# A change to a kernel

A Trainium2 kernel in raw Bass. Each change is traced through the code before it is run; then its result is given, and at the end why.

## The inputs

From the reference program:

~~~python
kernel_name = 'mk_prb_d1_jaxref_r8_9037d1'
_drawn_inputs = setup_inputs
def setup_inputs(seed: int=0):
    np.random.seed(seed)
    _w = jnp.asarray
    def _L0_attn_setup():
        import jax, jax.numpy as jnp
        import numpy as np
        EMBED_DIM = 128
        NUM_HEADS = 16
        HEAD_DIM = EMBED_DIM // NUM_HEADS
        BATCH = 2
        SEQ = 256
        NEG_INF = float('-inf')
        key = jax.random.key(seed)
        k1, k2, k3, k4, k5 = jax.random.split(key, 5)
        return {'query': jax.random.normal(k1, (BATCH, SEQ, EMBED_DIM), dtype=jnp.float32), 'key': jax.random.normal(k2, (BATCH, SEQ, EMBED_DIM), dtype=jnp.float32), 'value': jax.random.normal(k3, (BATCH, SEQ, EMBED_DIM), dtype=jnp.float32), 'in_proj_weight': jax.random.normal(k4, (3 * EMBED_DIM, EMBED_DIM), dtype=jnp.float32) * (1.0 / np.sqrt(EMBED_DIM)), 'out_proj_weight': jax.random.normal(k5, (EMBED_DIM, EMBED_DIM), dtype=jnp.float32) * (1.0 / np.sqrt(EMBED_DIM))}
    _L0_attn_in = _L0_attn_setup()
    def _L0_ffn_setup():
        import jax, jax.numpy as jnp
        import numpy as np
        H, I, E_ROUTED, TOP_K = (128, 352, 7, 2)
        B, S = (4, 256)
        def _expert(h, g, u, d):
            return jnp.einsum('...i,hi->...h', jax.nn.silu(h @ g.T) * (h @ u.T), d)
        key = jax.random.key(seed)
        ks = jax.random.split(key, 10)
        sc = 0.02
        return {'x': jax.random.normal(ks[0], (B, S, H), dtype=jnp.float32), 'sg': jax.random.normal(ks[1], (I, H), dtype=jnp.float32) * sc, 'su': jax.random.normal(ks[2], (I, H), dtype=jnp.float32) * sc, 'sd': jax.random.normal(ks[3], (H, I), dtype=jnp.float32) * sc, 'rg': jax.random.normal(ks[4], (E_ROUTED, I, H), dtype=jnp.float32) * sc, 'ru': jax.random.normal(ks[5], (E_ROUTED, I, H), dtype=jnp.float32) * sc, 'rd': jax.random.normal(ks[6], (E_ROUTED, H, I), dtype=jnp.float32) * sc, 'wr': jax.random.normal(ks[7], (E_ROUTED, H), dtype=jnp.float32) * sc, 'rb': jnp.zeros((E_ROUTED,), dtype=jnp.float32)}
    _L0_ffn_in = _L0_ffn_setup()
    _d = {'L0_attn_query': _L0_attn_in['query'], 'L0_attn_key': _L0_attn_in['key'], 'L0_attn_value': _L0_attn_in['value'], 'L0_attn_in_proj_weight': _L0_attn_in['in_proj_weight'], 'L0_attn_out_proj_weight': _L0_attn_in['out_proj_weight'], 'L0_ffn_sg': _L0_ffn_in['sg'], 'L0_ffn_su': _L0_ffn_in['su'], 'L0_ffn_sd': _L0_ffn_in['sd'], 'L0_ffn_rg': _L0_ffn_in['rg'], 'L0_ffn_ru': _L0_ffn_in['ru'], 'L0_ffn_rd': _L0_ffn_in['rd'], 'L0_ffn_wr': _L0_ffn_in['wr'], 'L0_ffn_rb': _L0_ffn_in['rb']}
    _x0 = _d['L0_attn_query']
    _d['L0_attn_query'] = jax.random.normal(jax.random.fold_in(jax.random.key(seed), 1), (16, 256, 128), dtype=_x0.dtype)
    del _x0
    return _d
def setup_inputs(seed=0):
    import zlib
    import numpy as np
    out = dict(_drawn_inputs(seed))
    spreads = {'L0_ffn_rb': (0.0, 0.8)}
    factors = {'L0_ffn_sg': 5.812,
     'L0_ffn_su': 5.644,
     'L0_ffn_sd': 5.678,
     'L0_ffn_rg': 8.0,
     'L0_ffn_ru': 8.0,
     'L0_ffn_rd': 8.0,
     'L0_ffn_wr': 8.0}
    for name, (base, spread) in spreads.items():
        noise = np.random.default_rng([zlib.crc32(name.encode()), seed]).standard_normal(out[name].shape)
        drawn = base * np.exp(spread * noise) if base else spread * noise
        out[name] = jnp.asarray(drawn.astype(out[name].dtype))
    for name, factor in factors.items():
        out[name] = (out[name] * factor).astype(out[name].dtype)
    return out
~~~

## The kernel

This version passes the check below.

~~~python
from contextlib import ExitStack
import numpy as np
import concourse.bass as bass
from concourse import mybir
F32 = mybir.dt.float32
F32R = mybir.dt.float32r
BF16 = mybir.dt.bfloat16
ALU = mybir.AluOpType
ACT = mybir.ActivationFunctionType
AX = mybir.AxisListType
NB, SEQ, EMB = 16, 256, 128
HEADS, HD = 16, 8
QUADS = 4
NQ = NB * QUADS
TILES = NB * SEQ // 128
TPC = 4
CH = TPC * 128
NC = TILES // TPC
EXP, INNER = 8, 352
ROUTED = EXP - 1
TPX = EXP * 3
ROWS = [128, 128, INNER - 256]
WE = 2 * INNER + 3 * 128
PIECE = EXP * WE // NB
N_PREP = 17
NEG = -1e30
SCALE = float(HD) ** -0.5
EPS = 1e-5
C_ID, C_MASK, C_COL, C_SEL = 0, 128, 256, 260
C_ALL = C_SEL + ROUTED * 128
S_IN, S_OUT, S_R, S_ALL = 0, 384, 512, 520
def constants():
    c = np.zeros((128, C_ALL), np.float32)
    p = np.arange(128)
    c[:, C_ID:C_ID + 128] = np.eye(128)
    c[:, C_MASK:C_MASK + 128] = np.where(p[:, None] >= p[None, :], 0.0, NEG)
    part = p % 32 // HD
    c[:, C_COL] = np.where(part == 1, -1.0, 0.0)
    c[:, C_COL + 1] = np.where(part == 2, -1.0, 0.0)
    c[(p % 32 == 24) | (p % 32 == 25), C_COL + 1] = 1.0
    c[(p % 32 == 24) | (p % 32 == 25), C_COL + 2] = 1.0
    for r in range(ROUTED):
        c[r, C_SEL + 128 * r:C_SEL + 128 * r + 128] = 1.0
        c[8 + r, C_SEL + 128 * r:C_SEL + 128 * r + 128] = 1.0
    return c
def build(nc, x_d, small_d, rb_d, w_d, const_d, out_d):
    with ExitStack() as ctx:
        def sb(name, shape, dt=F32):
            return ctx.enter_context(nc.sbuf_tensor("sb_" + name, shape, dt))
        def sem(name):
            return ctx.enter_context(nc.semaphore(name))
        x_sb = sb("x_sb", [128, TILES, 128])
        xh_all = sb("xh_all", [128, NB * SEQ], F32R)
        xl_all = sb("xl_all", [128, NB * SEQ], F32R)
        o_all = sb("o_all", [128, NB * SEQ])
        wh_all = sb("wh_all", [128, EXP * WE], F32R)
        wl_all = sb("wl_all", [128, EXP * WE], F32R)
        const = sb("const", [128, C_SEL])
        ident_r = sb("ident_r", [128, 128], F32R)
        small = sb("small", [128, S_ALL])
        small_h = sb("small_h", [128, S_ALL], F32R)
        small_l = sb("small_l", [128, S_ALL], F32R)
        sel_r = sb("sel_r", [16, ROUTED * 128], F32R)
        rb = sb("rb", [128, 8])
        logit = sb("logit", [128, 8, TILES])
        whl = sb("whl", [128, TILES, 16])
        ident = const[:, C_ID:C_ID + 128]
        work = sb("work", [128, 5120])
        ring = sb("ring", [128, 3072], F32R)
        P = [work[:, 1536 * k:1536 * k + 1536] for k in range(2)]
        sel_in = work[0:16, 0:ROUTED * 128]
        v_sb = work[:, 3072:4096].rearrange("p (s h c) -> p s h c", s=2, h=HEADS)
        q4 = [ring[:, 256 * k:256 * k + 256] for k in range(4)]
        q4b = [ring[:, 1024 + 256 * k:1280 + 256 * k] for k in range(2)]
        k4 = [ring[:, 1536 + 256 * k:1792 + 256 * k] for k in range(2)]
        xh = ring[:, 2048:2304]
        xl = ring[:, 2304:2560]
        kz = [sb(f"kz{k}", [128, 4, 256], F32R) for k in range(2)]
        mexp = [sb(f"mexp{k}", [128, 2, 128], F32R) for k in range(2)]
        negm = sb("negm", [128, 2, 4])
        hi4 = sb("hi4", [128, 512], F32R)
        ot = sb("ot", [128, 256])
        on = sb("on", [128, 2, 128])
        rden = sb("rden", [128, 2, 4])
        xn = sb("xn", [128, 2, 128])
        wqk_h = sb("wqk_h", [128, 2, QUADS, 128], F32R)
        wqk_l = sb("wqk_l", [128, 2, QUADS, 128], F32R)
        mask_b = sb("mask_b", [128, 128], BF16)
        ident_b = sb("ident_b", [128, 128], BF16)
        stats = sb("stats", [128, TILES, 6])
        mv = sb("mv", [128, TILES, 2])
        rstd = sb("rstd", [128, TILES])
        std = sb("std", [128, TILES])
        eps = sb("eps", [128, 1])
        stage = sb("stage", [128, PIECE])
        s_b = [work[:, 512 * k:512 * k + 512] for k in range(2)]
        hf = [work[:, 1024 + 512 * k:1536 + 512 * k] for k in range(2)]
        wb = [work[:, 2048 + 512 * k:2560 + 512 * k] for k in range(2)]
        acc = work[:, 3072:3584]
        yt = work[:, 3584:4096]
        ob = work[:, 4096:4608].rearrange("p (t e) -> p t e", t=TPC)
        hh = [ring[:, 1024 * k:1024 * k + 512] for k in range(3)]
        hl = [ring[:, 1024 * k + 512:1024 * k + 1024] for k in range(3)]
        oh, ol = [kz[0][:, 2 * k:2 * k + 2, :].rearrange("p a b -> p (a b)") for k in range(2)]
        wst = sb("wst", [128, TPC, 16])
        wtc = kz[1][0:16, 0:2, :].rearrange("p a b -> p (a b)")
        r_a, r_b, r_c, r_s = [work[:, 3072 + 256 * k:3328 + 256 * k].rearrange("p (e t) -> p e t", t=TILES)
                              for k in range(4)]
        ps = ctx.enter_context(nc.psum_tensor("ps", [128, 8, 512], F32))
        S0, J, X = ps[:, 0, :], ps[:, 6, :], ps[:, 7, :]
        S1 = ps[:, 1:3, :]
        T0 = ps[:, 3:5, :].rearrange("p b c -> p (b c)")
        T1 = ps[:, 5, :]
        G, U, Y = [ps[:, 0, :], ps[:, 1, :]], [ps[:, 2, :], ps[:, 3, :]], [ps[:, 4, :], ps[:, 5, :]]
        WB, FT = ps[:, 6, :], ps[:, 7, :]
        s_in = [sem(f"s_in{k}") for k in range(4)]
        s_cst = sem("s_cst")
        s_prep = sem("s_prep")
        s_std = sem("s_std")
        s_ms = sem("s_ms")
        names = ("proj hi q4 k4 S1 S0 maxa maxb mhi mx Mt q4b ST0 ST1 ea eb sel PV OT T rc nm "
                 "xn xT xh xl V va lg tT oT wcp wsp wld "
                 "var G U s mul hh hlP hlD dn B wbc yr acc0 add ohc olc wc wT wtc F ob out rt rx turnP turnS")
        s = {n: sem("s_" + n) for n in names.split()}
        s_kz = [sem(f"s_kz{k}") for k in range(2)]
        s_xp = sem("s_xp")
        w_v = w_d
        x_v = x_d.rearrange("b (s p) e -> p (b s) e", p=128)
        out_v = out_d.rearrange("b (s p) e -> p (b s) e", p=128)
        def steps(eng, body, groups, per, ahead, behind):
            total = groups * per
            last = groups - (1 if ahead else 0)
            def peeled(a, z):
                for n in range(a, z):
                    body(n // per, n % per, lambda off, n=n: 0 <= n + off < total)
            peeled(-ahead, per)
            with eng.Fori(1, last) as g:
                for k in range(per):
                    body(g, k, lambda off: True)
            peeled(last * per, total + behind)
        def pass_a(eng, body):
            steps(eng, body, NB, QUADS, 4, 2)
        def pass_b(eng, body):
            steps(eng, body, NC, TPX, 0, 6)
        def at(b, j, off):
            bb, jj = b + (j + off) // 4, (j + off) % 4
            return bb, jj, bb * 4 + (jj + 1)
        def kz_done(b, j, off):
            bb, jj, _ = at(b, j, off)
            return bb * 128 + 64 * (jj // 2 + 1)
        def batches(b, j, ok):
            if isinstance(b, int):
                return 0 <= b - 1 < NB, 0 <= b < NB, 0 <= b + 1 < NB
            return True, True, True
        def tl(c, u, off):
            v = (u + off) % TPX
            return c + (u + off) // TPX, v // 3, v % 3, v
        def split_ready(eng, c, u, off):
            cc, e, i, _ = tl(c, u, off)
            if i == 0:
                eng.wait_ge(s["hlP"], cc * EXP + (e + 1))
            else:
                eng.wait_ge(s["hlD"], cc * (2 * EXP) + (2 * e + i))
        block = ctx.enter_context(nc.Block())
        @block.sync
        def _(sp):
            sp.dma_start(const[:, :], const_d[:, 0:C_SEL]).then_inc(s_cst, 16)
            sp.dma_start(sel_in, const_d[0:16, C_SEL:C_ALL]).then_inc(s_cst, 16)
            sp.dma_start(small[:, :], small_d).then_inc(s_cst, 16)
            sp.dma_start(rb[:, :], rb_d.partition_broadcast(128)).then_inc(s_cst, 16)
            for k in range(4):
                sp.dma_start(x_sb[:, 8 * k:8 * k + 8, :], x_v[:, 8 * k:8 * k + 8, :]).then_inc(s_in[k], 16)
            def body(b, j, ok):
                if ok(2):
                    _, j2, m = at(b, j, 2)
                    sp.wait_ge(s["k4"], m)
                    sp.sem_inc(s["turnS"], 1)
                    if ok(0):
                        sp.wait_ge(s["ST1"], at(b, j, 0)[2])
                    else:
                        sp.wait_ge(s_ms, 2)
                    for h in range(4):
                        sp.dma_start(kz[j2 % 2][32 * h:32 * h + 32, h, :].bitcast(F32),
                                     k4[j2 % 2][32 * h:32 * h + 32, :].bitcast(F32)).then_inc(s_kz[j2 % 2], 16)
                _, _, nxt = batches(b, j, ok)
                if j == 2 and nxt:
                    sp.wait_ge(s["xh"], b + 2)
                    sp.wait_ge(s["xl"], b + 2)
                    sp.dma_start(xh_all[:, bass.ds((b + 1) * 256, 256)].bitcast(F32), xh.bitcast(F32)).then_inc(s_xp, 16)
                    sp.dma_start(xl_all[:, bass.ds((b + 1) * 256, 256)].bitcast(F32), xl.bitcast(F32)).then_inc(s_xp, 16)
                if j == 0 and batches(b, j, ok)[1]:
                    if not isinstance(b, int) or b > 0:
                        sp.wait_ge(s["wsp"], b)
                    sp.dma_start(stage[:, :], w_v[:, bass.ds(b * PIECE, PIECE)]).then_inc(s["wld"], 16)
            pass_a(sp, body)
            sp.sem_inc(s["out"], 16)
            def out_chunk(c):
                sp.wait_ge(s["ob"], c + 2)
                sp.dma_start(out_v[:, bass.ds(c * TPC, TPC), :], ob).then_inc(s["out"], 16)
                sp.wait_ge(s["out"], c * 16 + 32)
                sp.sem_inc(s["turnS"], 1)
            with sp.Fori(0, NC) as c:
                out_chunk(c)
        @block.gpsimd
        def _(pool):
            pool.memset(kz[0][:, :, :].bitcast(F32), 0.0).then_inc(s_ms, 1)
            pool.memset(kz[1][:, :, :].bitcast(F32), 0.0).then_inc(s_ms, 1)
            pool.memset(mexp[0][:, :, :].bitcast(F32), 0.0).then_inc(s_ms, 1)
            pool.memset(mexp[1][:, :, :].bitcast(F32), 0.0).then_inc(s_ms, 1)
            pool.memset(v_sb[:, :, :, :], 0.0).then_inc(s_ms, 1)
            pool.wait_ge(s_ms, 5)
            pool.memset(v_sb[:, :, :, HD:HD + 1], 1.0).then_inc(s_ms, 1)
            pool.memset(whl[:, :, :], 0.0).then_inc(s_ms, 1)
            def body(b, j, ok):
                if ok(0):
                    _, j0, m = at(b, j, 0)
                    for ev, o in (("ea", P[j0 % 2][:, 0:1024].rearrange("p (h q) -> p h q", h=4)[:, :, 0:128]),
                                  ("eb", P[j0 % 2][:, 1024:1536].rearrange("p (h q) -> p h q", h=4))):
                        pool.wait_ge(s[ev], m)
                        pool.sem_inc(s["turnP"], 1)
                        pool.affine_select(out=o, in_=o, compare_op=ALU.is_ge, fill=0.0, base=0,
                                           pattern=[[0, 4], [1, 128]], channel_multiplier=-1)\
                            .then_inc(s["sel"], 1)
                if j == 2 and batches(b, j, ok)[1]:
                    pool.wait_ge(s["wld"], b * 16 + 16)
                    cols = bass.ds(b * PIECE, PIECE)
                    pool.tensor_copy(wh_all[:, cols], stage[:, :]).then_inc(s["wcp"], 1)
                    pool.wait_ge(s["wcp"], b + 1)
                    pool.tensor_tensor(wl_all[:, cols], stage[:, :], wh_all[:, cols].bitcast(F32),
                                       ALU.subtract).then_inc(s["wsp"], 1)
            pass_a(pool, body)
            def tile(c, u, ok):
                t = c * TPX + u
                if ok(-1) and tl(c, u, -1)[2] == 0:
                    _, _, i, v = tl(c, u, -1)
                    r = ROWS[i]
                    pool.wait_ge(s["hh"], t)
                    pool.tensor_tensor(hl[v % 3][0:r, :], hf[v % 2][0:r, :], hh[v % 3][0:r, :].bitcast(F32),
                                       ALU.subtract).then_inc(s["hlP"], 1)
                if ok(-3) and u % 3 == 2:
                    cc, e, _, _ = tl(c, u, -3)
                    if e >= 1:
                        pool.wait_ge(s["yr"], cc * EXP + (e + 1))
                        pool.tensor_tensor(acc, acc, yt, ALU.add).then_inc(s["add"], 1)
            pass_b(pool, tile)
        @block.scalar
        def _(act):
            act.wait_ge(s["var"], 2)
            act.activation(std[:, :], mv[:, :, 1], ACT.Sqrt, bias=eps[:, 0:1]).then_inc(s_std, 1)
            def body(b, j, ok):
                prev, cur, nxt = batches(b, j, ok)
                if j == 1 and prev:
                    act.wait_ge(s["tT"], b)
                    act.activation(o_all[:, bass.ds((b - 1) * 256, 256)], X[:, 256:512], ACT.Copy)\
                        .then_inc(s["oT"], 1)
                if j == 1 and nxt:
                    act.wait_ge(s["xT"], b + 2)
                    if not isinstance(b, int) or b >= 0:
                        act.wait_ge(s_xp, b * 32 + 32)
                    act.activation(xh, J[:, 0:256], ACT.Copy).then_inc(s["xh"], 1)
                if ok(0):
                    _, j0, m = at(b, j, 0)
                    act.wait_ge(s["ST0"], m)
                    if ok(-2):
                        act.wait_ge(s["PV"], at(b, j, -2)[2])
                    act.activation(P[j0 % 2][:, 0:1024], T0, ACT.Exp, scale=SCALE).then_inc(s["ea"], 1)
                    act.wait_ge(s["ST1"], m)
                    act.activation(P[j0 % 2][:, 1024:1536], T1, ACT.Exp, scale=SCALE).then_inc(s["eb"], 1)
                if ok(-1):
                    _, _, m = at(b, j, -1)
                    act.wait_ge(s["PV"], m)
                    if ok(-2):
                        act.wait_ge(s["T"], at(b, j, -2)[2])
                    act.activation(ot[:, :], X[:, 0:256], ACT.Copy).then_inc(s["OT"], 1)
                if j == 0 and cur:
                    act.wait_ge(s["lg"], b + 1)
                    if not isinstance(b, int) or b > 0:
                        act.wait_ge(s["PV"], at(b, j, -1)[2])
                    else:
                        act.wait_ge(s_ms, 6)
                    act.activation(v_sb[:, :, :, 0:HD],
                                   J[:, 0:256].rearrange("p (s h d) -> p s h d", s=2, h=HEADS), ACT.Copy)\
                        .then_inc(s["va"], 1)
                if ok(3):
                    _, _, m = at(b, j, 3)
                    act.wait_ge(s["proj"], m)
                    if ok(2) :
                        act.wait_ge(s["k4"], at(b, j, 2)[2])
                    act.activation(hi4[:, 0:256], J[:, 0:256], ACT.Copy).then_inc(s["hi"], 1)
                    act.activation(hi4[:, 256:512], J[:, 256:512], ACT.Identity,
                                   bias=const[:, C_COL + 2:C_COL + 3]).then_inc(s["hi"], 1)
            pass_a(act, body)
            act.wait_ge(s["rt"], 3)
            act.activation(r_a[:, 0:7, :], r_b[:, 0:7, :], ACT.Exp).then_inc(s["rx"], 1)
            def tile(c, u, ok):
                t = c * TPX + u
                e, i = u // 3, u % 3
                if ok(0) and u == 0:
                    if ok(-TPX):
                        act.wait_ge(s["dn"], (c - 1) * TPX + 1)
                    act.activation(oh, o_all[:, bass.ds(c * CH, CH)], ACT.Copy).then_inc(s["ohc"], 1)
                if ok(0):
                    r = ROWS[i]
                    act.wait_ge(s["G"], t + 1)
                    if ok(-2):
                        act.wait_ge(s["mul"], t - 1)
                    act.activation(s_b[u % 2][0:r, :], G[u % 2][0:r, :], ACT.Silu).then_inc(s["s"], 1)
                if ok(-1):
                    v = tl(c, u, -1)[3]
                    r = ROWS[v % 3]
                    act.wait_ge(s["mul"], t)
                    if ok(-4):
                        act.wait_ge(s["dn"], t - 3)
                    act.activation(hh[v % 3][0:r, :], hf[v % 2][0:r, :], ACT.Copy).then_inc(s["hh"], 1)
                if ok(0) and u == 2:
                    act.wait_ge(s["wT"], c + 1)
                    act.activation(wtc, FT[0:16, :], ACT.Copy).then_inc(s["wtc"], 1)
                if ok(0) and e >= 1 and i == 1:
                    act.wait_ge(s["B"], c * ROUTED + e)
                    if e > 1 or ok(-TPX):
                        act.wait_ge(s["yr"], c * EXP + (e - 1))
                    act.activation(wb[e % 2], WB, ACT.Copy).then_inc(s["wbc"], 1)
            pass_b(act, tile)
        @block.tensor
        def _(pe):
            def mm3(out, wh, wl, xh_, xl_, start, stop):
                pe.matmul(out, wh, xh_, start=start, stop=False, skip_group_check=True)
                pe.matmul(out, wh, xl_, start=False, stop=False, skip_group_check=True)
                return pe.matmul(out, wl, xh_, start=False, stop=stop, skip_group_check=True)
            pe.wait_ge(s_prep, N_PREP)
            pe.wait_ge(s_ms, 4)
            def body(b, j, ok):
                prev, cur, nxt = batches(b, j, ok)
                if j == 1 and prev:
                    pe.wait_ge(s["nm"], b * 4)
                    for t in range(2):
                        last = pe.transpose(X[:, 256 + 128 * t:384 + 128 * t], on[:, t, :], ident)
                    last.then_inc(s["tT"], 1)
                if ok(1):
                    _, j1, m = at(b, j, 1)
                    pe.wait_ge(s["q4"], m)
                    pe.wait_ge(s_kz[j1 % 2], kz_done(b, j, 1))
                    if ok(0):
                        pe.wait_ge(s["q4b"], at(b, j, 0)[2])
                    for g in range(2):
                        pe.matmul(S1[:, g, :], q4[j1][:, 128:256],
                                  kz[j1 % 2][:, 2 * g:2 * g + 2, :].rearrange("p h k -> p (h k)"),
                                  start=True, stop=False, skip_group_check=True)
                        for h in range(2):
                            last = pe.matmul(S1[:, g, 256 * h + 128:256 * h + 256], ident_b[:, :], mask_b[:, :],
                                             start=False, stop=(h == 1), skip_group_check=True)
                    last.then_inc(s["S1"], 1)
                    pe.matmul(S0, q4[j1][:, 0:128], kz[j1 % 2][:, :, 0:128], start=True, stop=False,
                              skip_group_check=True)
                    for h in range(4):
                        last = pe.matmul(S0[:, 128 * h:128 * h + 128], ident_b[:, :], mask_b[:, :],
                                         start=False, stop=(h == 3), skip_group_check=True)
                    last.then_inc(s["S0"], 1)
                if j == 1 and nxt:
                    pe.wait_ge(s["xn"], b + 2)
                    for t in range(2):
                        last = pe.transpose(J[:, 128 * t:128 * t + 128], xn[:, t, :], ident)
                    last.then_inc(s["xT"], 1)
                if j == 0 and cur:
                    for t in range(2):
                        for k, (lh, w) in enumerate(((xh, small_h), (xl, small_h), (xh, small_l))):
                            pe.matmul(J[:, 128 * t:128 * t + 128], lh[:, 128 * t:128 * t + 128],
                                      w[:, S_IN + 256:S_IN + 384], start=(t == 0 and k == 0), stop=(k == 2),
                                      skip_group_check=True)
                            last = pe.matmul(J[:, 256 + 8 * t:264 + 8 * t], lh[:, 128 * t:128 * t + 128],
                                             w[:, S_R:S_R + 8], start=False, stop=(k == 2),
                                             skip_group_check=True)
                    last.then_inc(s["V"], 1)
                if ok(0):
                    _, j0, m = at(b, j, 0)
                    z = kz[j0 % 2]
                    if not ok(1):
                        pe.wait_ge(s["q4b"], m)
                    if ok(-1):
                        pe.wait_ge(s["ea"], at(b, j, -1)[2])
                    for h in range(4):
                        last = pe.matmul(T0[:, 256 * h:256 * h + 256], z[:, h, 0:128], q4b[j0 % 2],
                                         start=True, stop=True)
                    last.then_inc(s["ST0"], 1)
                    if ok(-1):
                        pe.wait_ge(s["eb"], at(b, j, -1)[2])
                    for h in range(4):
                        last = pe.matmul(T1[:, 128 * h:128 * h + 128], z[:, h, 128:256],
                                         q4b[j0 % 2][:, 128:256], start=True, stop=True)
                    last.then_inc(s["ST1"], 1)
                if ok(-1):
                    bb, j9, m = at(b, j, -1)
                    pe.wait_ge(s["sel"], m * 2)
                    pe.wait_ge(s["va"], bb + 1)
                    if ok(-2):
                        pe.wait_ge(s["nm"], at(b, j, -2)[2])
                    if j == 1 and prev:
                        pe.wait_ge(s["oT"], b)
                    for h in range(4):
                        pe.matmul(X[32 * h:32 * h + 32, 0:256], v_sb[:, 0, 4 * j9 + h, :],
                                  P[j9 % 2][:, 256 * h:256 * h + 256], start=True, stop=False,
                                  skip_group_check=True)
                    for h in range(4):
                        last = pe.matmul(X[32 * h:32 * h + 32, 128:256], v_sb[:, 1, 4 * j9 + h, :],
                                         P[j9 % 2][:, 1024 + 128 * h:1152 + 128 * h], start=False, stop=True,
                                         skip_group_check=True)
                    last.then_inc(s["PV"], 1)
                if ok(3):
                    bb, j3, m = at(b, j, 3)
                    pe.wait_ge(s["xh"], bb + 1)
                    pe.wait_ge(s["xl"], bb + 1)
                    if j == 0 and cur:
                        pe.wait_ge(s["va"], b + 1)
                        pe.wait_ge(s["lg"], b + 1)
                    if ok(2):
                        pe.wait_ge(s["k4"], at(b, j, 2)[2])
                    for w in range(2):
                        last = mm3(J[:, 256 * w:256 * w + 256], wqk_h[:, w, j3, :], wqk_l[:, w, j3, :],
                                   xh, xl, w == 0, w == 1)
                    last.then_inc(s["proj"], 1)
                if ok(-1):
                    _, _, m = at(b, j, -1)
                    pe.wait_ge(s["OT"], m)
                    for t in range(2):
                        last = pe.transpose(X[:, 256 + 128 * t:384 + 128 * t], ot[:, 128 * t:128 * t + 128], ident)
                    last.then_inc(s["T"], 1)
                if ok(1):
                    _, j1, m = at(b, j, 1)
                    pe.wait_ge(s["mx"], m)
                    for t in range(2):
                        last = pe.matmul(S0[:, 128 * t:128 * t + 128], mexp[j1 % 2][:, t, :], ident_r[:, :],
                                         start=True, stop=True)
                    last.then_inc(s["Mt"], 1)
            pass_a(pe, body)
            pe.wait_ge(s["oT"], NB)
            pe.wait_ge(s_xp, NB * 32)
            pe.wait_ge(s["wsp"], NB)
            def tile(c, u, ok):
                e, i = u // 3, u % 3
                t = c * TPX + u
                if ok(0) and u == 1:
                    pe.wait_ge(s["wc"], c + 1)
                    if ok(-TPX):
                        pe.wait_ge(s["ob"], c)
                    for k in range(TPC):
                        last = pe.transpose(FT[0:16, 128 * k:128 * k + 128], wst[:, k, :], ident)
                    last.then_inc(s["wT"], 1)
                if ok(0) and e >= 1 and i == 0:
                    if e == 1:
                        pe.wait_ge(s["wtc"], c + 1)
                    if e > 1 or ok(-TPX):
                        pe.wait_ge(s["wbc"], c * ROUTED + (e - 1))
                    pe.matmul(WB, sel_r[:, 128 * (e - 1):128 * e], wtc, start=True, stop=True)\
                        .then_inc(s["B"], 1)
                if ok(0):
                    r = ROWS[i]
                    if ok(-2):
                        pe.wait_ge(s["mul"], t - 1)
                    xs = [a[:, bass.ds(c * CH, CH)] for a in (xh_all, xl_all)]
                    for k, (o, ev) in enumerate(((G[u % 2], "G"), (U[u % 2], "U"))):
                        w0 = e * WE + k * INNER + 128 * i
                        mm3(o[0:r, :], wh_all[:, w0:w0 + r], wl_all[:, w0:w0 + r], *xs, True, True)\
                            .then_inc(s[ev], 1)
                if ok(-2):
                    cc, de, di, v = tl(c, u, -2)
                    r = ROWS[di]
                    if di == 0 and ok(-8):
                        pe.wait_ge(s["yr"], cc * EXP + (de - 1))
                    if v == 0:
                        pe.wait_ge(s["ohc"], cc + 1)
                        pe.wait_ge(s["olc"], cc + 1)
                        mm3(Y[0], small_h[:, S_OUT:S_OUT + 128], small_l[:, S_OUT:S_OUT + 128],
                            oh, ol, True, False)
                    pe.wait_ge(s["hh"], t - 1)
                    split_ready(pe, c, u, -2)
                    w0 = de * WE + 2 * INNER + 128 * di
                    mm3(Y[de % 2], wh_all[0:r, w0:w0 + 128], wl_all[0:r, w0:w0 + 128],
                        hh[v % 3][0:r, :], hl[v % 3][0:r, :], di == 0 and v > 0, di == 2)\
                        .then_inc(s["dn"], 1)
                if u == 4 and ok(-TPX):
                    pe.wait_ge(s["add"], c * ROUTED)
                    if ok(0):
                        pe.wait_ge(s["wtc"], c + 1)
                    for k in range(TPC):
                        last = pe.transpose(FT[:, 128 * k:128 * k + 128], acc[:, 128 * k:128 * k + 128], ident)
                    last.then_inc(s["F"], 1)
            pass_b(pe, tile)
        @block.vector
        def _(dve):
            chain = [0]
            def link(ins, wait=True):
                chain[0] += 1
                ins.then_inc(s_prep, 1)
                if wait:
                    dve.wait_ge(s_prep, chain[0])
            dve.memset(eps[:, :], EPS)
            for k in range(4):
                dve.wait_ge(s_in[k], 16)
                for t in range(8 * k, 8 * k + 8):
                    last = dve.bn_stats(stats[:, t, :], x_sb[:, t, :])
            last.then_inc(s["var"], 1)
            dve.wait_ge(s["var"], 1)
            for t in range(TILES):
                last = dve.bn_aggr(mv[:, t, :], stats[:, t, :])
            last.then_inc(s["var"], 1)
            dve.wait_ge(s_cst, 64)
            dve.tensor_copy(ident_r[:, :], ident)
            dve.tensor_copy(ident_b[:, :], ident)
            dve.tensor_copy(mask_b[:, :], const[:, C_MASK:C_MASK + 128])
            dve.tensor_copy(sel_r[:, :], sel_in)
            link(dve.tensor_copy(small_h[:, :], small[:, :]))
            link(dve.tensor_tensor(small_l[:, :], small[:, :], small_h[:, :].bitcast(F32), ALU.subtract))
            for src, dst in ((small_h, wqk_h), (small_l, wqk_l)):
                link(dve.memset(dst[:, :, :, :].bitcast(F32), 0.0))
                for w in range(2):
                    v = src[:, S_IN + 128 * w:S_IN + 128 * w + 128].bitcast(F32)
                    v = v.rearrange("p (h d) -> p h d", h=HEADS)
                    o = dst[:, w, :, :].rearrange("p q (h c) -> p (q h) c", h=4)
                    for r in range(3):
                        link(dve.tensor_copy(o[:, :, HD * r:HD * r + HD], v), wait=False)
            dve.wait_ge(s_std, 1)
            link(dve.reciprocal(rstd[:, :], std[:, :]))
            assert chain[0] == N_PREP
            def body(b, j, ok):
                prev, cur, nxt = batches(b, j, ok)
                if j == 0 and nxt:
                    if ok(-4) or cur:
                        dve.wait_ge(s["xT"], b + 1)
                    for t in range(2):
                        k = (b + 1) * 2 + t
                        last = dve.tensor_scalar(xn[:, t, :], x_sb[:, bass.ds(k, 1), :].rearrange("p a e -> p (a e)"),
                                                 mv[:, bass.ds(k, 1), 0], rstd[:, bass.ds(k, 1)],
                                                 ALU.subtract, ALU.mult)
                    last.then_inc(s["xn"], 1)
                if ok(1):
                    _, j1, m = at(b, j, 1)
                    dve.wait_ge(s["S1"], m)
                    if ok(0):
                        dve.wait_ge(s["mx"], at(b, j, 0)[2])
                    dve.tensor_reduce(negm[:, 1, :], S1.rearrange("p g (h k) -> p (g h) k", h=2), AX.X,
                                      ALU.max, negate=True).then_inc(s["maxa"], 1)
                if j == 1 and nxt:
                    dve.wait_ge(s["xh"], b + 2)
                    if cur:
                        dve.wait_ge(s_xp, b * 32 + 32)
                    dve.tensor_tensor(xl, J[:, 0:256], xh.bitcast(F32), ALU.subtract).then_inc(s["xl"], 1)
                if ok(1):
                    dve.wait_ge(s["S0"], m)
                    dve.tensor_reduce(negm[:, 0, :], S0.rearrange("p (h k) -> p h k", h=4), AX.X,
                                      ALU.max, negate=True).then_inc(s["maxb"], 1)
                    slots = mexp[j1 % 2].rearrange("p t (h c) -> p t h c", c=32)
                    dve.wait_ge(s["maxa"], m)
                    dve.wait_ge(s["maxb"], m)
                    if ok(-1):
                        dve.wait_ge(s["Mt"], at(b, j, -1)[2])
                    else:
                        dve.wait_ge(s_ms, 4)
                    dve.tensor_copy(slots[:, :, :, 24], negm[:, :, :]).then_inc(s["mhi"], 1)
                    dve.wait_ge(s["mhi"], m)
                    dve.tensor_tensor(slots[:, :, :, 25], negm[:, :, :], slots[:, :, :, 24].bitcast(F32),
                                      ALU.subtract).then_inc(s["mx"], 1)
                if j == 0 and cur:
                    dve.wait_ge(s["V"], b + 1)
                    dve.tensor_copy(logit[:, :, bass.ds(b * 2, 2)],
                                    J[:, 256:272].rearrange("p (t e) -> p e t", t=2)).then_inc(s["lg"], 1)
                if ok(3):
                    _, j3, m3 = at(b, j, 3)
                    dve.wait_ge(s["hi"], m3 * 2)
                    if ok(-1):
                        dve.wait_ge(s["q4b"], at(b, j, -1)[2])
                    dve.scalar_tensor_tensor(q4[j3], hi4[:, 0:256].bitcast(F32), const[:, C_COL:C_COL + 1],
                                             J[:, 0:256], ALU.mult, ALU.add).then_inc(s["q4"], 1)
                    if ok(1):
                        dve.wait_ge(s_kz[(j + 1) % 2], kz_done(b, j, 1))
                    dve.scalar_tensor_tensor(k4[j3 % 2], hi4[:, 256:512].bitcast(F32),
                                             const[:, C_COL + 1:C_COL + 2], J[:, 256:512], ALU.mult, ALU.add)\
                        .then_inc(s["k4"], 1)
                if ok(-1):
                    _, j9, m9 = at(b, j, -1)
                    view = X[:, 256:512].rearrange("p (t h c) -> p t h c", t=2, c=32)
                    dve.wait_ge(s["T"], m9)
                    if ok(-2):
                        dve.wait_ge(s["nm"], at(b, j, -2)[2])
                    dve.reciprocal(rden[:, :, :], view[:, :, :, HD]).then_inc(s["rc"], 1)
                    dve.wait_ge(s["rc"], m9)
                    if j == 1 and prev:
                        dve.wait_ge(s["tT"], b)
                    dve.tensor_tensor(on[:, :, 32 * j9:32 * j9 + 32].rearrange("p t (h d) -> p t h d", h=4),
                                      view[:, :, :, 0:HD], rden[:, :, :].unsqueeze(3).to_broadcast([128, 2, 4, HD]),
                                      ALU.mult).then_inc(s["nm"], 1)
                if ok(1):
                    dve.wait_ge(s["Mt"], m)
                    if ok(-1):
                        dve.wait_ge(s["ST1"], at(b, j, -1)[2])
                    dve.tensor_tensor(q4b[j1 % 2], S0[:, 0:256], q4[j1].bitcast(F32), ALU.add)\
                        .then_inc(s["q4b"], 1)
            pass_a(dve, body)
            cnt = [0]
            def rt(ins):
                cnt[0] += 1
                ins.then_inc(s["rt"], 1)
                dve.wait_ge(s["rt"], cnt[0])
            n = ROUTED
            def over(ap):
                return ap.unsqueeze(1).to_broadcast([128, n, TILES])
            dve.wait_ge(s["lg"], NB)
            rt(dve.tensor_tensor(r_a[:, 0:n, :], logit[:, 0:n, :],
                                 rb[:, 0:n].unsqueeze(2).to_broadcast([128, n, TILES]), ALU.add))
            rt(dve.tensor_reduce(r_s[:, 0, :], r_a[:, 0:n, :].rearrange("p e t -> p t e"), AX.X, ALU.max))
            rt(dve.tensor_tensor(r_b[:, 0:n, :], r_a[:, 0:n, :], over(r_s[:, 0, :]), ALU.subtract))
            dve.wait_ge(s["rx"], 1)
            rt(dve.tensor_reduce(r_s[:, 1, :], r_a[:, 0:n, :].rearrange("p e t -> p t e"), AX.X, ALU.add))
            rt(dve.reciprocal(r_s[:, 2, :], r_s[:, 1, :]))
            rt(dve.tensor_tensor(r_a[:, 0:n, :], r_a[:, 0:n, :], over(r_s[:, 2, :]), ALU.mult))
            for e in range(n):
                rt(dve.memset(r_b[:, e, :], float(n - 1 - e)))
            for d in range(1, n):
                rt(dve.tensor_tensor(r_c[:, 0:n - d, :], r_a[:, 0:n - d, :], r_a[:, d:n, :], ALU.is_ge))
                rt(dve.tensor_tensor(r_b[:, d:n, :], r_b[:, d:n, :], r_c[:, 0:n - d, :], ALU.add))
                rt(dve.tensor_tensor(r_b[:, 0:n - d, :], r_b[:, 0:n - d, :], r_c[:, 0:n - d, :], ALU.subtract))
            rt(dve.tensor_scalar(r_c[:, 0:n, :], r_b[:, 0:n, :], 1.5, None, ALU.is_lt))
            rt(dve.tensor_tensor(r_c[:, 0:n, :], r_c[:, 0:n, :], r_a[:, 0:n, :], ALU.mult))
            rt(dve.tensor_reduce(r_s[:, 0, :], r_c[:, 0:n, :].rearrange("p e t -> p t e"), AX.X, ALU.add))
            rt(dve.reciprocal(r_s[:, 1, :], r_s[:, 0, :]))
            rt(dve.tensor_tensor(r_b[:, 0:n, :], r_c[:, 0:n, :], over(r_s[:, 1, :]), ALU.mult))
            dve.wait_ge(s_ms, 7)
            w_te = r_b[:, 0:n, :].rearrange("p e t -> p t e")
            rt(dve.tensor_copy(whl[:, :, 0:n].bitcast(F32R), w_te))
            rt(dve.tensor_tensor(whl[:, :, 8:8 + n], w_te, whl[:, :, 0:n], ALU.subtract))
            dve.sem_inc(s["ob"], 1)
            def tile(c, u, ok):
                t = c * TPX + u
                e, i = u // 3, u % 3
                if ok(0) and u == 0:
                    if ok(-TPX):
                        dve.wait_ge(s["wT"], c)
                    dve.tensor_copy(wst[:, :, :], whl[:, bass.ds(c * TPC, TPC), :]).then_inc(s["wc"], 1)
                    dve.wait_ge(s["ohc"], c + 1)
                    dve.tensor_tensor(ol, o_all[:, bass.ds(c * CH, CH)], oh.bitcast(F32),
                                      ALU.subtract).then_inc(s["olc"], 1)
                if ok(0):
                    r = ROWS[i]
                    dve.wait_ge(s["s"], t + 1)
                    dve.wait_ge(s["U"], t + 1)
                    if ok(-2):
                        dve.wait_ge(s["hh"], t - 1)
                        split_ready(dve, c, u, -2)
                    dve.tensor_tensor(hf[u % 2][0:r, :], U[u % 2][0:r, :], s_b[u % 2][0:r, :], ALU.mult)\
                        .then_inc(s["mul"], 1)
                if ok(-1) and tl(c, u, -1)[2] != 0:
                    v = tl(c, u, -1)[3]
                    r = ROWS[v % 3]
                    dve.wait_ge(s["hh"], t)
                    dve.tensor_tensor(hl[v % 3][0:r, :], hf[v % 2][0:r, :], hh[v % 3][0:r, :].bitcast(F32),
                                      ALU.subtract).then_inc(s["hlD"], 1)
                if u == 5 and ok(-TPX):
                    dve.wait_ge(s["F"], c)
                    dve.wait_ge(s["out"], c * 16)
                    dve.tensor_tensor(ob, FT.rearrange("p (t e) -> p t e", t=TPC),
                                      x_sb[:, bass.ds((c - 1) * TPC, TPC), :], ALU.add).then_inc(s["ob"], 1)
                if ok(-3) and i == 2:
                    cc, ye, _, _ = tl(c, u, -3)
                    dve.wait_ge(s["dn"], t - 2)
                    if ye == 0:
                        if ok(-TPX):
                            dve.wait_ge(s["F"], cc)
                        dve.tensor_copy(acc, Y[0]).then_inc(s["yr"], 1)
                    else:
                        dve.wait_ge(s["wbc"], cc * ROUTED + ye)
                        if ok(-6) and ye > 1 or ok(-TPX):
                            dve.wait_ge(s["add"], cc * ROUTED + (ye - 1))
                        dve.tensor_tensor(yt, Y[ye % 2], wb[ye % 2], ALU.mult).then_inc(s["yr"], 1)
            pass_b(dve, tile)
def kernel(**inputs):
    import concourse.bacc as bacc
    from concourse.bass_utils import run_bass_kernel_spmd
    f = {k.split("_", 1)[1]: np.asarray(v) for k, v in inputs.items()}
    gate = np.concatenate([f["ffn_sg"][None], f["ffn_rg"]])
    up = np.concatenate([f["ffn_su"][None], f["ffn_ru"]])
    down = np.concatenate([f["ffn_sd"][None], f["ffn_rd"]])
    down = np.pad(down, ((0, 0), (0, 0), (0, 3 * 128 - INNER)))
    down = down.reshape(EXP, EMB, 3, 128).transpose(3, 0, 2, 1).reshape(128, EXP, 3 * EMB)
    w = np.concatenate([gate.transpose(2, 0, 1), up.transpose(2, 0, 1), down], axis=2)
    small = np.concatenate([f["attn_in_proj_weight"].T, f["attn_out_proj_weight"].T,
                            np.pad(f["ffn_wr"], ((0, 1), (0, 0))).T], axis=1)
    arrays = {
        "x": np.ascontiguousarray(f["attn_query"]),
        "small": np.ascontiguousarray(small),
        "rb": np.pad(f["ffn_rb"], (0, 1)),
        "w": np.ascontiguousarray(w.reshape(128, EXP * WE)),
        "consts": constants(),
    }
    nc = bacc.Bacc("TRN2", target_bir_lowering=False, num_devices=1)
    aps = [nc.dram_tensor(k, a.shape, F32, kind="ExternalInput").ap() for k, a in arrays.items()]
    out = nc.dram_tensor("out", (NB, SEQ, EMB), F32, kind="ExternalOutput").ap()
    build(nc, *aps, out)
    return run_bass_kernel_spmd(nc, [arrays], core_ids=[0]).results[0]["out"]
~~~

## The check

Each version is built for the chip and then run in the instruction-level simulator with its race detector on. The run must end, and the outputs must be finite and agree with the reference within bounds. A version can fail by a data race, a semaphore race, a deadlock, NaN or inf, wrong values, a read of memory that it has not written, or a refusal by the build. The simulator fills memory that was never written with NaN and refuses most reads of bytes that still belong to an earlier tile.

## Change 1, to the kernel above

~~~diff
--- before.py
+++ after.py
@@ -341,21 +341,24 @@
                     pe.wait_ge(s["q4"], m)
                     pe.wait_ge(s_kz[j1 % 2], kz_done(b, j, 1))
                     if ok(0):
-                        pe.wait_ge(s["q4b"], at(b, j, 0)[2])
+                        pe.wait_ge(s["maxa"], at(b, j, 0)[2])
                     for g in range(2):
                         pe.matmul(S1[:, g, :], q4[j1][:, 128:256],
                                   kz[j1 % 2][:, 2 * g:2 * g + 2, :].rearrange("p h k -> p (h k)"),
                                   start=True, stop=False, skip_group_check=True)
-                        for h in range(2):
-                            last = pe.matmul(S1[:, g, 256 * h + 128:256 * h + 256], ident_b[:, :], mask_b[:, :],
-                                             start=False, stop=(h == 1), skip_group_check=True)
+                        diag = S1[:, g, :].rearrange("p (h k) -> p h k", h=2)[:, :, 128:256]
+                        last = pe.matmul(diag, ident_b[:, :], mask_b[:, :].unsqueeze(1).to_broadcast([128, 2, 128]),
+                                         start=False, stop=True, skip_group_check=True)
                     last.then_inc(s["S1"], 1)
+                    if ok(0):
+                        pe.wait_ge(s["q4b"], at(b, j, 0)[2])
                     pe.matmul(S0, q4[j1][:, 0:128], kz[j1 % 2][:, :, 0:128], start=True, stop=False,
                               skip_group_check=True)
-                    for h in range(4):
-                        last = pe.matmul(S0[:, 128 * h:128 * h + 128], ident_b[:, :], mask_b[:, :],
-                                         start=False, stop=(h == 3), skip_group_check=True)
+                    last = pe.matmul(S0, ident_b[:, :], mask_b[:, :].unsqueeze(1).to_broadcast([128, 4, 128]),
+                                     start=False, stop=True, skip_group_check=True)
                     last.then_inc(s["S0"], 1)
+                if j < 2 and ok(2):
+                    pe.wait_ge(s["k4"], at(b, j, 2)[2])
                 if j == 1 and nxt:
                     pe.wait_ge(s["xn"], b + 2)
                     for t in range(2):
@@ -559,6 +562,12 @@
                     dve.wait_ge(s["mhi"], m)
                     dve.tensor_tensor(slots[:, :, :, 25], negm[:, :, :], slots[:, :, :, 24].bitcast(F32),
                                       ALU.subtract).then_inc(s["mx"], 1)
+                if ok(1):
+                    dve.wait_ge(s["Mt"], m)
+                    if ok(-1):
+                        dve.wait_ge(s["ST1"], at(b, j, -1)[2])
+                    dve.tensor_tensor(q4b[j1 % 2], S0[:, 0:256], q4[j1].bitcast(F32), ALU.add)\
+                        .then_inc(s["q4b"], 1)
                 if j == 0 and cur:
                     dve.wait_ge(s["V"], b + 1)
                     dve.tensor_copy(logit[:, :, bass.ds(b * 2, 2)],
@@ -588,12 +597,6 @@
                     dve.tensor_tensor(on[:, :, 32 * j9:32 * j9 + 32].rearrange("p t (h d) -> p t h d", h=4),
                                       view[:, :, :, 0:HD], rden[:, :, :].unsqueeze(3).to_broadcast([128, 2, 4, HD]),
                                       ALU.mult).then_inc(s["nm"], 1)
-                if ok(1):
-                    dve.wait_ge(s["Mt"], m)
-                    if ok(-1):
-                        dve.wait_ge(s["ST1"], at(b, j, -1)[2])
-                    dve.tensor_tensor(q4b[j1 % 2], S0[:, 0:256], q4[j1].bitcast(F32), ALU.add)\
-                        .then_inc(s["q4b"], 1)
             pass_a(dve, body)
             cnt = [0]
             def rt(ins):
~~~

### Trace

1. The diff, in order.
   - PE, `ok(1)` block: the wait before S1 (PSUM banks 1-2) goes from `q4b` to `maxa`, same value `at(b, j, 0)[2]`.
   - The two mask matmuls per bank of S1 become one with output `diag`, shape [128, 2, 128], and a broadcast bf16 mask.
   - The `q4b` wait moves to just before the S0 matmul (bank 0), and S0's four mask matmuls become one over 512 columns.
   - New PE wait: `if j < 2 and ok(2)`, on `k4`.
   - DVE: the block `Mt` wait, `ST1` wait, `q4b` add moves from the end of the body to just after `mx`. It now precedes the `lg` copy, `q4`/`k4`, and `rc`/`nm`.
   - PE's `Mt` matmuls are not in the diff. They remain the last block of PE's body.

2. S1 guard. Does `maxa` at index m-1 protect banks 1-2? The only reader of S1 is `dve.tensor_reduce(negm[:, 1, :], S1...)`, which carries `.then_inc(s["maxa"], 1)`. At n=0 the wait is for 1, raised by DVE's body at n=-1. The guard covers the single reader.

3. S0 guard. Bank 0 is read by `maxb` and by the `q4b` add, and written by the `Mt` matmuls. The `q4b` add follows all of those through `Mt` and `maxb`. PE waits on `q4b` before S0's first `start=True`. That order holds.

4. Mask matmuls. `diag` for bank g views 512 columns as [2, 256] and keeps 128:256 of each, so it names columns 128-255 and 384-511, the same columns as before. The moving operand has 2*128 = 256 columns, and S0's has 4*128 = 512, at the limit of one bank (512 fp32). The output stays within one bank and partitions come from dim 0. The first matmul of each group has `start=True` over the full bank, so in the Trainium skill's account of PSUM accumulation the later one without the flag adds. The bf16 operands are unchanged in kind, and the mask is a source whose zero step only repeats reads. Values agree with the old form.

5. New `k4` wait, first trips. `k4` index m for off=2 at trip n is issued in DVE's body n-1 (`ok(3)` there). With n=-4 and -3, `ok(2)` is false. At n=0 the wait is for 3, produced in DVE's n=-1 body. Does n=-1 finish on DVE? That depends on the moved block, taken next.

6. DVE n=-1 (b=-1, j=3). `ok(1)` is true, m=1. After `mx` 1, DVE blocks on `Mt` 1. PE in n=-1 runs S1, S0, then `ok(3)`: `xh` 1 and `xl` 1 (from n=-3) and `k4` 2 (from DVE n=-2), then proj 3. The `j == 0` waits do not apply. `ok(-1)` is false. It then waits `mx` 1 and issues `Mt` 1. DVE proceeds: `q4b` 1; then `hi` 6 from ACT (which waits proj 3 and `k4` 2), `s_kz[0]` 64, `q4` 3 and `k4` 3. So n=-1 completes on both engines.

7. n=0 (b=0, j=0), PE, in program order.
   - Waits `q4` 2, `s_kz[1]` >= 64 and `maxa` 1, all met; S1 raises `S1` to 2. Waits `q4b` 1, met; S0 raises `S0` to 2. Waits `k4` 3, met.
   - `j == 0 and cur`: the V matmuls into bank 6, `V` = 1.
   - `ok(0)`: `ST0` 1 and `ST1` 1. `ok(-1)` is false.
   - `ok(3)`: `xh` 1 and `xl` 1 are met, then `if j == 0 and cur: pe.wait_ge(s["va"], b + 1)` and `pe.wait_ge(s["lg"], b + 1)`, both for 1.
   - Only after that: proj 4, then `pe.wait_ge(s["mx"], m)` and the matmuls raising `Mt` to 2.

8. n=0, DVE, in program order. `xn`, then `maxa` 2, `maxb` 2, `mhi` 2, `mx` 2. Then the moved block with `_, j1, m = at(0, 0, 1)`, so m=2: `dve.wait_ge(s["Mt"], m)` needs `Mt` >= 2. The `lg` copy, `dve.wait_ge(s["V"], b + 1)` and `.then_inc(s["lg"], 1)`, now stands after that wait.

9. Can anything else raise `lg` or `va`, or let PE go on? `lg` is incremented only by that DVE `tensor_copy`. `va` is incremented only by ACT, after `act.wait_ge(s["lg"], b + 1)`. `Mt` is incremented only by PE's last block. So DVE at `Mt` >= 2 waits for PE; PE at `va` >= 1 waits for ACT; ACT at `lg` >= 1 waits for DVE. Each wait sits in its engine's own instruction stream ahead of the instruction that would release the next one. Nothing leads out of the cycle.

10. Before the change, `lg` was issued ahead of the `Mt` wait in the same DVE body, so `va` and proj followed and then `Mt`. The move removed exactly that order. In trips with j=1, 2 or 3 the PE block has no `va`/`lg` wait for the current batch, so the early `Mt` wait is satisfiable there. Every j=0 trip with a current batch has the cycle, b=0 being the first.

11. Remaining places, for something earlier. At n=-1 and n=0, `q4b[j1 % 2]` is written to slots 0 and 1 and read only by ST0/ST1 after a `q4b` wait. The `ST1` wait moved with the block, and from n=1 on it asks for `at(b, j, -1)[2]`, issued by PE one trip earlier. `q4[1]` is finished in n=-2, before its add. Pool and SP streams are untouched. No unordered pair appears before n=0.

12. Weighing: the broadcast matmul operands and the S1 guard raise no fault. The certain fault on every schedule is the three-engine cycle at b=0, j=0, from the moved DVE block standing ahead of the `lg` copy. The forecast is a deadlock, met in the first batch before any output is written.

Verdict before the run: it deadlocks (chance of passing: 2 in 100).

### Result

The version deadlocked.

~~~text
DeadlockException: Deadlock detected!
simulate(): machine quiescent with 9 timeline(s) still parked — deadlock:
  Core 0: ACT waits for DVE, DVE waits for PE, PE waits for ACT.
  The program has branches, so an instruction said to be still to come may never run.
  Core 0: ACT is stuck at I-476 (EventSemaphore, just before kernel.py:281): s_lg (Sem136) is 0 and must be >= 1. DVE I-2712 (TensorCopy, kernel.py:573) would add 1, but comes 1 instruction after I-2710, where DVE is stuck; 2 more instructions would add to it.
  Core 0: DVE is stuck at I-2710 (TensorTensor, kernel.py:569): s_Mt (Sem118) is 1 and must be >= 2. PE I-1196 (Matmult, kernel.py:434) would add 1, but comes 8 instructions after I-1187, where PE is stuck; 10 more instructions would add to it.
  Core 0: PE is stuck at I-1187 (EventSemaphore, just before kernel.py:327): s_va (Sem135) is 0 and must be >= 1. ACT I-477 (Activation, kernel.py:281) would add 1, but comes 1 instruction after I-476, where ACT is stuck; 2 more instructions would add to it.
  Core 0: SP is stuck at I-87 (EventSemaphore, just before kernel.py:183): s_k4 (Sem111) is 3 and must be >= 4. DVE I-2716 (TensorScalarPtr, kernel.py:584) would add 1, but comes 3 instructions after I-2710, where DVE is stuck; 8 more instructions would add to it.
  Core 0: PL is stuck at I-241 (EventSemaphore, just before kernel.py:221): s_ea (Sem122) is 1 and mus
~~~

## Trying a fix

Steps 9 and 10 found it: the message's ACT at `s_lg` 0 of 1, DVE at `s_Mt` 1 of 2, and PE at `s_va` 0 of 1. The repair puts the `lg` copy before the early `Mt` wait, leaving the add ahead of `q4`/`k4`.

~~~diff
--- before.py
+++ after.py
@@ -563,4 +563,8 @@
                     dve.tensor_tensor(slots[:, :, :, 25], negm[:, :, :], slots[:, :, :, 24].bitcast(F32),
                                       ALU.subtract).then_inc(s["mx"], 1)
+                if j == 0 and cur:
+                    dve.wait_ge(s["V"], b + 1)
+                    dve.tensor_copy(logit[:, :, bass.ds(b * 2, 2)],
+                                    J[:, 256:272].rearrange("p (t e) -> p e t", t=2)).then_inc(s["lg"], 1)
                 if ok(1):
                     dve.wait_ge(s["Mt"], m)
@@ -569,8 +573,4 @@
                     dve.tensor_tensor(q4b[j1 % 2], S0[:, 0:256], q4[j1].bitcast(F32), ALU.add)\
                         .then_inc(s["q4b"], 1)
-                if j == 0 and cur:
-                    dve.wait_ge(s["V"], b + 1)
-                    dve.tensor_copy(logit[:, :, bass.ds(b * 2, 2)],
-                                    J[:, 256:272].rearrange("p (t e) -> p e t", t=2)).then_inc(s["lg"], 1)
                 if ok(3):
                     _, j3, m3 = at(b, j, 3)
~~~

PE issues V before its `va` and `lg` waits, so DVE can raise `lg`, ACT `va`, and PE then reaches `Mt`. The other DVE counts that PE needs before `Mt`, `k4` at offset 2 and `nm` at offset -2, come from the previous DVE trip. The remaining risk is a race uncovered because `q4b` no longer follows `k4` and `nm`; the new `k4` wait guards bank 6 and the `nm` waits guard bank 7, so a pass is likely. Chance of passing: 90 in 100.

The patched version passed the check.

The run confirms that the cycle is gone and no race shows; the patched version was not run on a chip. The patch cures the fault, but in j=0 trips the `q4b` add gives up its place ahead of the `V` wait. By the code, placing PE's `Mt` block before its `ok(3)` block would break the cycle too (not run). The forecast's list omits `q4`, `maxa`, `q4b` and, at j=1, `xn`, all from earlier trips, and also `mx` and, at j=1, `xl`: same-trip counts, raised before the `Mt` wait.

## Why change 1 failed

Each engine's wait holds back every later increment in its own stream, so an increment that another engine needs before it can satisfy the wait has to stand ahead of it. The code and the message give this rule. Before the change the `lg` copy stood ahead of the `Mt` wait and needed only `V`. A chip would hang too, because nothing else can satisfy these waits (not run).

The trace in hindsight. The cause was reached correctly. Steps 7 to 9 decided it.

Step 10 is false where it says trips with j=1, 2 or 3 have "no `va`/`lg` wait for the current batch". PE's `ok(-1)` block has `pe.wait_ge(s["va"], bb + 1)`, and for j=1, 2, 3 its `bb` is b, so it does wait for the current batch's `va`. Once the `lg` copy completes in the j=0 trip, that wait can be met, so the verdict stands.

The patched version keeps the merged mask matmuls, the `maxa` guard on S1 and the added `k4` wait, and the check found no fault in them, in the simulator only.

To carry over. When a blocking wait and its instruction are moved earlier in one engine's body, list each increment that now comes after the wait, and check whether the engine that must satisfy the wait needs one of them first, directly or through other engines, including the waits that occur only in one trip of the group, such as j=0.
